# A change to a kernel

A Trainium2 kernel in raw Bass. Each change is traced through the code before it is run; then its result is given, and at the end why.

## The inputs

From the reference program:

~~~python
kernel_name = 'mk_adj_ffn_d1_adj_r2_d91a1e'
~~~

The reference program's inputs, by name, type and shape:

~~~text
x: float32 [1354, 512]
adj: float32 [1354, 1354]
L0_gnn_adj_scaling_factor: float32 []
L0_gnn_weight: float32 [512, 512]
L0_gnn_wgt_alpha: float32 []
L0_gnn_act_alpha: float32 []
L0_gnn_act_alpha2: float32 []
L0_ffn_Wr: float32 [512, 4]
L0_ffn_br: float32 [4]
L0_ffn_ln_g: float32 [4, 512]
L0_ffn_ln_b: float32 [4, 512]
L0_ffn_W_attn: float32 [4, 512, 1536]
L0_ffn_b_attn: float32 [4, 1536]
L0_ffn_W_proj: float32 [4, 512, 512]
L0_ffn_b_proj: float32 [4, 512]
~~~

## The kernel

This version passes the check below. Parts that the changes do not touch are left out, as marked.

~~~python
import concourse.bass as bass
from concourse import mybir
from contextlib import ExitStack
F32 = mybir.dt.float32
F16 = mybir.dt.float16
ALU = mybir.AluOpType
ACT = mybir.ActivationFunctionType
AXX = mybir.AxisListType.X
N, D, E, H = 1354, 512, 4, 16
HD = D // H
P = 128
T = -(-N // P)
TW = [min(P, N - P * t) for t in range(T)]
NP = T * P
QW = 512
NB = -(-N // QW)
BW = [min(QW, N - QW * c) for c in range(NB)]
BT = [list(range(4 * c, min(4 * c + 4, T))) for c in range(NB)]
C = D // P
KC = E * C
G = D // P
HG = P // HD
# ... lines 23 to 28 stand in the diff
LATE = 99512
EPS = 1e-5
MAGIC = 1.5 * 2.0 ** 23
XS = 2.0 ** -10
AS = 2.0 ** 6
MS = 2.0 ** 6
BIG = 2.0 ** 15
SCALE = HD ** -0.5
ROWS = [(c, r) for c in range(NB) for r in BT[0] + (BT[1] if c else []) + (BT[2] if c > 1 else [])]
NR = len(ROWS)
MAXP = [(t, p) for t in range(T) for p in range(t // 4 + 1)]
NM = len(MAXP)
NPC = NM + NB
VSTEPS = NB
# ... lines 43 to 47 left out
def pieces_of(k):
# ... lines 49 to 51 left out
    if k >= PRE:
        j, s = divmod(k - PRE, NR)
        if j < HG - 1:
            for p in range(NPC):
                at = p * 16 // NM if p < NM else 18 + p - NM
# ... lines 57 to 59 left out
def proj_by(k):
    total = NBLK * NMM
# ... lines 62 to 67 left out
    before = 12 * VSTEPS + 4 * (PRE - VSTEPS)
    s = min(k + 1 - PRE, SLOTS)
    return before + (total - before) * s // SLOTS
def blocks_of(k):
    return [n for n in range(NBLK) if proj_by(k - 1) < NMM * (n + 1) <= proj_by(k)]
def max_count(q):
# ... lines 74 to 83 stand in the diff
    ctx = ExitStack()
    with ctx:
        def sb(name, shape, dt):
            return ctx.enter_context(nc.sbuf_tensor(name, shape, dt))
        def sem(name):
            return ctx.enter_context(nc.semaphore(name))
        def carve(arena, at, shape, dt):
            size = 1
            for s in shape:
                size *= s
            nbytes = size * (4 if dt == F32 else 2)
            v = arena[:, at // 2:(at + nbytes) // 2]
            if dt == F32:
                v = v.bitcast(F32)
            if len(shape) == 2:
                v = v.rearrange("p (a b) -> p a b", b=shape[1])
            if len(shape) == 3:
                v = v.rearrange("p (a b c) -> p a b c", b=shape[1], c=shape[2])
            if len(shape) == 4:
                v = v.rearrange("p (a b c d) -> p a b c d", b=shape[1], c=shape[2], d=shape[3])
            return v, at + nbytes
        a_arena = sb("a_arena", [P, 2 * KC * N], F16)
        a_parts, _ = carve(a_arena, 0, [2, KC, N], F16)
        wstage = sb("wstage", [P, KC, P], F32)
        wq_part = sb("wq_part", [P, 2, KC, P], F16)
        ident32 = sb("ident32", [P, P], F32)
        ident16 = sb("ident16", [P, P], F16)
        neg_ident = sb("neg_ident", [P, P], F16)
        mask_k_over_q = sb("mask_k_over_q", [P, 2, P], F16)
        score = sb("score", [P, T, E], F32)
        score_rows = sb("score_rows", [96, N], F16)
        bias_rows = sb("bias_rows", [96, 3 * D], F16)
        bproj_rows = sb("bproj_rows", [96, D], F16)
        max_parts = sb("max_parts", [P, T, NB], F32)
        neg_max = sb("neg_max", [P, T], F32)
        neg_max16 = sb("neg_max16", [P, T], F16)
        s4 = sb("s4", [P, 4], F32)
        lnp = sb("lnp", [P, 2, KC], F32)
        br_sb = sb("br_sb", [P, E], F32)
        wr_sb = sb("wr_sb", [P, C, E], F32)
        stats = sb("stats", [P, 64], F32)
# ... lines 125 to 131 stand in the diff
        o += o % 4
        p_parts, o = carve(late, o, [4, 2, QW], F16)
        p_whole, o = carve(late, o, [2, QW], F32)
# ... lines 135 to 142 stand in the diff
        xm, o = carve(late, o, [2, D], F32)
        early = o
        x1t, o = carve(late, o, [2, D], F32)
        y_t, o = carve(late, o, [D], F32)
        xn_t, o = carve(late, o, [D], F32)
        xnT, o = carve(late, o, [2, C, QW], F32)
        assert o <= LATE, o
        xtmp, o = carve(late, early, [2, D], F32)
        stmp, o = carve(late, o, [2, D], F32)
        wraw, o = carve(late, o, [C * D], F32)
        wtmp, o = carve(late, o, [C * D], F32)
        assert o <= LATE, o
        ADJ_STAGE = 4
        adj_stage, o = carve(a_arena, 0, [ADJ_STAGE, N], F32)
        xqT, o = carve(a_arena, o, [2, C, N], F16)
        xq, o = carve(a_arena, o, [2, 2, D], F16)
        xe, o = carve(a_arena, o, [T, D], F32)
        wint, o = carve(a_arena, o, [C, D], F16)
        ones32, o = carve(a_arena, o, [P], F32)
        assert o <= 4 * KC * N, o
        wp_parts, o = carve(a_arena, 0, [2, KC, D], F16)
        ctxT, o = carve(a_arena, o, [2, 2, C, P], F16)
        x1_in, o = carve(a_arena, o, [2, D], F32)
# ... lines 166 to 173 stand in the diff
        x1_dram = nc.dram_tensor("x1_scratch", (N, D), F32, kind="Internal").ap()
        ps = ctx.enter_context(nc.psum_tensor("ps", [P, 8, QW], F32))
        def bank16(b):
            return ps[:, b, :].bitcast(F16)
        def w_part(i, part, kc):
            return wq_part[:, part, kc, :] if i == 0 else wkv_part[:, i - 1, part, kc, :]
# ... lines 180 to 204 left out
        gnn_done = sem("gnn_done")
        xm_loaded = [sem(f"xm_loaded{i}") for i in range(2)]
        x1_ready = sem("x1_ready")
        x1_stored = [sem(f"x1_stored{i}") for i in range(2)]
        xn_ready = sem("xn_ready")
        xn_transposed = sem("xn_transposed")
        xnT_ready = sem("xnT_ready")
        logits_done = sem("logits_done")
        logits_ready = sem("logits_ready")
        router_exp = sem("router_exp")
        score_ready = sem("score_ready")
        score_transposed = sem("score_transposed")
        score_rows_ready = sem("score_rows_ready")
# ... lines 218 to 225 stand in the diff
        proj_done = sem("proj_done")
        proj_hi = sem("proj_hi")
        proj_lo = sem("proj_lo")
        qk_loaded = [sem(f"qk_loaded{j}") for j in range(HG)]
# ... lines 230 to 260 left out
        def _(sp):
            for dst, src in ((s4[:, :], scal), (lnp[:, 0, :], lng), (lnp[:, 1, :], lnb),
                             (br_sb[:, :], br), (wr_sb[:, :, :], wr)):
                sp.dma_start(dst, src).then_inc(consts_loaded, 16)
            sp.dma_start(wraw, gw).then_inc(wraw_loaded, 16)
# ... lines 266 to 268 left out
            sp.dma_start(xe[:TW[-1], T - 1, :], x[P * (T - 1):N, :]).then_inc(xe_loaded[2], 16)
            for t in range(ADJ_STAGE):
                sp.dma_start(adj_stage[:TW[t], t, :], adjt[P * t:P * t + TW[t], :]).then_inc(adj_loaded[t], 16)
            for q in range(3):
                sp.dma_start(braw[32 * q:32 * q + E, 0:3 * D], ba).then_inc(biases_loaded, 16)
                sp.dma_start(braw[32 * q:32 * q + E, 3 * D:4 * D], bp).then_inc(biases_loaded, 16)
            for t in range(ADJ_STAGE, T):
                sp.wait_ge(adj_lo, t - ADJ_STAGE + 1)
                sp.dma_start(adj_stage[:TW[t], t % ADJ_STAGE, :], adjt[P * t:P * t + TW[t], :])\
                    .then_inc(adj_loaded[t % ADJ_STAGE], 16)
            for t in range(T):
                if t >= 2:
                    sp.wait_ge(x1_ready, t - 1)
                sp.dma_start(xm[:TW[t], t % 2, :], x[P * t:P * t + TW[t], :]).then_inc(xm_loaded[t % 2], 16)
                if t >= 1:
                    sp.wait_ge(x1_ready, t)
                    sp.dma_start(x1_dram[P * (t - 1):P * t, :], x1t[:, (t - 1) % 2, :])\
                        .then_inc(x1_stored[(t - 1) % 2], 16)
            sp.wait_ge(x1_ready, T)
            sp.dma_start(x1_dram[P * (T - 1):N, :], x1t[:TW[-1], (T - 1) % 2, :])\
                .then_inc(x1_stored[(T - 1) % 2], 16)
            def load_stack(j):
                for q, (part_q, part_k) in enumerate(((0, 0), (1, 0), (0, 1))):
# ... lines 292 to 297 stand in the diff
            with sp.Fori(0, G - 1) as g:
                sp.wait_ge(proj_lo, g * NBLK + 2 * NBLK)
                for j in range(HG):
# ... lines 301 to 308 stand in the diff
                sp.dma_start(x1_in[:TW[t], t % 2, :], x1_dram[P * t:P * t + TW[t], :]).then_inc(x1_loaded[t % 2], 16)
                if t >= 1:
                    sp.wait_ge(acc_ready, t)
                    sp.dma_start(out[P * (t - 1):P * t, :], acc[:, (t - 1) % 2, :])\
                        .then_inc(out_stored[(t - 1) % 2], 16)
            sp.wait_ge(acc_ready, T)
            sp.dma_start(out[P * (T - 1):N, :], acc[:TW[-1], (T - 1) % 2, :]).then_inc(out_stored[(T - 1) % 2], 16)
            for i in range(2):
                sp.wait_ge(out_stored[i], 16 * len(range(i, T, 2)))
        @block.gpsimd
        def _(pool):
# ... lines 320 to 346 left out
            def inverse_root(n, w, dst, src):
                pool.wait_ge(var_ready, n + 1)
                pool.tensor_tensor(dst, src, stats[:w, 11:12], ALU.pow).then_inc(rstd_ready, 1)
# ... lines 350 to 353 left out
            for t in range(T):
# ... lines 355 to 357 left out
                pool.tensor_tensor(xq[:TW[t], t % 2, 1], xe[:TW[t], t, :], xq[:TW[t], t % 2, 0],
                                   ALU.subtract).then_inc(xq_ready, 1)
                pool.wait_ge(adj_hi, t + 1)
                pool.tensor_tensor(adj_parts[:TW[t], 1, t, :], adj_stage[:TW[t], t % ADJ_STAGE, :],
                                   adj_parts[:TW[t], 0, t, :], ALU.subtract).then_inc(adj_lo, 1)
            def load_w(s):
                pool.dma_start(wstage[:, :, :], wa[s]).then_inc(w_loaded, 16)
            def split_w(i, s):
                pool.wait_ge(w_loaded, s * 16 + 16)
                dst = wq_part[:, :, :, :] if i == 0 else wkv_part[:, i - 1, :, :, :]
                pool.tensor_tensor(dst[:, 0], wstage[:, :, :], one[:, 0:1].unsqueeze(2).to_broadcast([P, KC, P]),
                                   ALU.mult).then_inc(w_hi, 1)
                pool.wait_ge(w_hi, s + 1)
                pool.tensor_tensor(dst[:, 1], wstage[:, :, :], dst[:, 0], ALU.subtract).then_inc(w_split, 1)
            pool.wait_ge(biases_split, 2)
            load_w(0)
            split_w(0, 0)
            for s in range(MID_STEPS):
                for m, q in ((s, 0), (s - 1, 1)):
# ... lines 377 to 395 stand in the diff
                for i in range(3):
                    pool.wait_ge(w_split, g * 3 + 3 + i)
                    load_w(g * 3 + 3 + i)
                    pool.wait_ge(proj_done, g * NBLK + NB * (i + 1))
                    split_w(i, g * 3 + 3 + i)
            pool.wait_ge(proj_done, G * NBLK)
            for q in range(KC // 4):
                pool.wait_ge(w_split if q == 0 else wp_split, 3 * G if q == 0 else q)
                pool.dma_start(wp_stage, wp[:, 4 * q:4 * q + 4, :]).then_inc(wp_loaded, 16)
                pool.wait_ge(wp_loaded, 16 * q + 16)
                pool.tensor_copy(wp_parts[:, 0, 4 * q:4 * q + 4, :], wp_stage).then_inc(wp_hi, 1)
                pool.wait_ge(wp_hi, q + 1)
                pool.tensor_tensor(wp_parts[:, 1, 4 * q:4 * q + 4, :], wp_stage,
                                   wp_parts[:, 0, 4 * q:4 * q + 4, :], ALU.subtract).then_inc(wp_split, 1)
        @block.scalar
        def _(act):
            act.wait_ge(gnn_scales, 1)
            for s in range(T + 3):
                if s < T:
# ... lines 415 to 418 left out
                    act.activation(xq[:w, s % 2, 0], xe[:w, s, :], ACT.Copy).then_inc(xq_hi, 1)
                    act.wait_ge(adj_scaled, s + 1)
                    act.activation(adj_parts[:w, 0, s, :], adj_stage[:w, s % ADJ_STAGE, :], ACT.Copy)\
                        .then_inc(adj_hi, 1)
                t = s - 1
                if 0 <= t < T:
                    act.wait_ge(xq_transposed, t + 1)
                    act.activation(xqT[:, :, :, P * t:P * t + TW[t]],
                                   bank16(t % 2).rearrange("p (h c n) -> p h c n", h=2, c=C)[:, :, :, :TW[t]],
                                   ACT.Copy).then_inc(xqT_ready, 1)
                t = s - 3
                if t >= 0:
                    act.wait_ge(sup_done, t + 1)
                    if t >= 2:
                        act.wait_ge(sup_read, t - 1)
                    act.activation(stmp[:TW[t], t % 2], ps[:TW[t], 2 + t % 2, :], ACT.Relu,
# ... lines 435 to 441 stand in the diff
                act.wait_ge(logits_ready, m + 1)
                act.activation(tile_stats[:TW[m], m % SR, 8:12], tile_stats[:TW[m], m % SR, 4:8], ACT.Exp,
                               bias=tile_stats[:TW[m], m % SR, 12:13],
                               accum_out=tile_stats[:TW[m], m % SR, 13:14]).then_inc(router_exp, 1)
            def rows(m):
# ... lines 447 to 491 stand in the diff
                        act.wait_ge(v_transposed, g * VSTEPS + k + 1)
                        src = bank16(6 + k % 2).rearrange("p (h t j d) -> p h t j d", h=2, t=4, j=HG)
                        full = [t for t in BT[k] if TW[t] == P]
                        ins = act.activation(v_tiles[:, full[0]:full[-1] + 1, :, 0:HD],
                                             src[:, 0, 0:len(full)], ACT.Copy)
                        if len(full) < len(BT[k]):
                            w = TW[-1]
                            ins = act.activation(v_tiles[:w, T - 1, :, 0:HD], src[:w, 0, len(full)], ACT.Copy)
                        ins.then_inc(v_hi, 1)
                    R = row_of(k)
                    if R is not None:
                        c, r = ROWS[R % NR]
                        q0, q1 = max(QW * c, P * r), QW * c + BW[c]
# ... lines 505 to 508 left out
                        act.activation(p_whole[:kw, R % 2, :q1 - q0], ps[:kw, 2 + R % 2, :q1 - q0], ACT.Exp,
                                       scale=SCALE).then_inc(exp_done, 1)
                    L = row_of(k - 1)
                    if L is not None:
                        c, r = ROWS[L % NR]
                        q0, q1 = max(QW * c, P * r), QW * c + BW[c]
# ... lines 515 to 518 left out
                        act.activation(p_parts[:kw, L % 4, 0, :q1 - q0], p_whole[:kw, L % 2, :q1 - q0],
                                       ACT.Copy).then_inc(p_hi, 1)
                    for q in pieces_of(k):
                        if q % NPC >= NM:
                            j, c = q // NPC, q % NPC - NM
                            act.wait_ge(piece_done, g * HG * NPC + q + 1)
                            act.activation(stack_q[96:97, j, QW * c:QW * c + BW[c]],
# ... lines 526 to 532 stand in the diff
                        n = len(BT[B % NB])
                        act.wait_ge(pv_row_done, g * SLOTS + L + 1)
                        if B >= 2:
                            act.wait_ge(ctx_written, g * HG * NB + B - 1)
                        whole = len([t for t in BT[B % NB] if TW[t] == P])
                        src = ps[:, 6 + B % 2, :n * VW].rearrange("p (t v) -> p t v", v=VW)
                        ins = act.activation(pv_copy[:, B % 2, :whole, :], src[:, :whole], ACT.Copy)
                        if whole < n:
                            ins = act.activation(pv_copy[:TW[-1], B % 2, whole, :], src[:TW[-1], whole], ACT.Copy)
# ... lines 542 to 545 left out
            for m in range(T):
                act.wait_ge(ctx_transposed, m + 1)
                if m >= 2:
                    act.wait_ge(out_done, E * (m - 1))
                act.activation(ctxT[:, m % 2, 0, :, :TW[m]],
                               ps[:, m % 2, :].rearrange("p (c n) -> p c n", c=C)[:, :, :TW[m]],
                               ACT.Copy).then_inc(ctxT_hi, 1)
        @block.vector
        def _(dve):
# ... lines 555 to 571 left out
            V.tensor_scalar(stats[:, 18:19], stats[:, 18:19], s4[:, 0:1], None, ALU.mult).then_inc(gnn_scales, 1)
# ... lines 573 to 593 left out
            V.tensor_tensor(stats[:, 8:9], stats[:, 6:7], stats[:, 6:7], ALU.mult).then_inc(wstat_in, 1)
            dve.wait_ge(wstat_out, 2)
            link(V.tensor_scalar(stats[:, 9:10], ps[:, 5, 0:1], 1.0 / P, stats[:, 5:6], ALU.mult, ALU.add))
            V.tensor_scalar(stats[:, 9:10], stats[:, 9:10], float(D * D) / (D * D - 1), None,
                            ALU.mult).then_inc(var_ready, 1)
# ... lines 599 to 602 left out
            V.tensor_scalar(wint.rearrange("p c n -> p (c n)"), wtmp, MAGIC, MAGIC, ALU.add,
                            ALU.subtract).then_inc(wint_ready, 1)
            dve.wait_ge(biases_loaded, 16 * 6)
            for rows_, at, n in ((bias_rows, 0, 3 * D), (bproj_rows, 3 * D, D)):
# ... lines 607 to 609 left out
                V.tensor_tensor(rows_[64:64 + E, 0:n], braw[64:64 + E, at:at + n], rows_[64:64 + E, 0:n],
                                ALU.subtract).then_inc(biases_split, 1)
# ... lines 612 to 619 left out
            def scale_adj(t):
                dve.wait_ge(adj_loaded[t % ADJ_STAGE], 16 * (t // ADJ_STAGE + 1))
                V.tensor_scalar(adj_stage[:TW[t], t % ADJ_STAGE, :], adj_stage[:TW[t], t % ADJ_STAGE, :],
                                stats[:TW[t], 20:21], None, ALU.mult).then_inc(adj_scaled, 1)
            def quantise_support(t):
# ... lines 625 to 631 left out
                V.tensor_scalar(sup_q[:w, t, :], stmp[:w, t % 2], MAGIC, None, ALU.subtract).then_inc(sup_read, 1)
# ... lines 633 to 642 left out
            def residual(m):
                w, st = TW[m], tile_stats[:TW[m], m % SR, :]
                dve.wait_ge(gnn_done, m + 1)
                dve.wait_ge(xm_loaded[m % 2], 16 * (m // 2 + 1))
                if m >= 2:
                    dve.wait_ge(x1_stored[m % 2], 16 * (m // 2))
                x1 = x1t[:w, m % 2, :]
                V.scalar_tensor_tensor(out=x1, in0=ps[:w, 2 + m % 2, :], scalar=stats[:w, 18:19],
                                       in1=xm[:w, m % 2, :], op0=ALU.mult, op1=ALU.add).then_inc(x1_ready, 1)
# ... lines 652 to 664 left out
            def layernorm_again(m):
# ... lines 666 to 669 left out
                V.tensor_scalar(xn_t[:w], y_t[:w], st[:, 20:21], st[:, 22:23], ALU.subtract,
                                ALU.mult).then_inc(xn_ready, 1)
# ... lines 672 to 674 left out
            def logits(m):
                w, st = TW[m], tile_stats[:TW[m], m % SR, :]
                dve.wait_ge(logits_done, m + 1)
                link(V.scalar_tensor_tensor(out=st[:, 4:8], in0=ps[:w, 5, 0:E], scalar=st[:, 23:24],
                                            in1=st[:, 0:4], op0=ALU.mult, op1=ALU.add))
                V.tensor_reduce(out=st[:, 12:13], in_=st[:, 4:8], axis=AXX, op=ALU.max,
                                negate=True).then_inc(logits_ready, 1)
            def router(m):
                w, st = TW[m], tile_stats[:TW[m], m % SR, :]
                dve.wait_ge(router_exp, m + 1)
                link(V.reciprocal(st[:, 19:20], st[:, 13:14]))
                link(V.tensor_scalar(score[:w, m, :], st[:, 8:12], st[:, 19:20], None, ALU.mult))
                if m >= 2:
                    dve.wait_ge(score_transposed, m - 1)
                V.tensor_copy(sc96[:w, m % 2, 64:64 + E], score[:w, m, :])
# ... lines 690 to 721 stand in the diff
                        dve.wait_ge(v_hi, g * VSTEPS + k + 1)
                        src = bank16(6 + k % 2).rearrange("p (h t j d) -> p h t j d", h=2, t=4, j=HG)
                        full = [t for t in BT[k] if TW[t] == P]
                        ins = V.tensor_copy(v_tiles[:, full[0]:full[-1] + 1, :, HD:2 * HD], src[:, 1, 0:len(full)])
                        if len(full) < len(BT[k]):
# ... lines 727 to 729 left out
                    for q in pieces_of(k):
                        j, p = divmod(q, NPC)
                        if p >= NM:
                            continue
                        t, b = MAXP[p]
                        kw = min(P * t + TW[t], QW * (b + 1)) - QW * b
                        dve.wait_ge(piece_done, g * HG * NPC + q + 1)
                        V.tensor_reduce(out=max_parts[:TW[t], t, b:b + 1], in_=ps[:TW[t], 4 + q % 2, :kw],
                                        axis=AXX, op=ALU.max).then_inc(max_read, 1)
                        if p == NM - 1:
                            dve.wait_ge(max_read, g * HG * NM + (j + 1) * NM)
                            dve.wait_ge(neg_max_ready, g * HG + j)
                            V.tensor_reduce(out=neg_max[:, :], in_=max_parts[:, :, :], axis=AXX, op=ALU.max,
                                            negate=True).then_inc(neg_max_made, 1)
                            dve.wait_ge(neg_max_made, g * HG + j + 1)
                            if j >= 1:
                                dve.wait_ge(max_row_written, g * HG * NB + NB * j)
                            w = TW[-1]
                            V.tensor_scalar(neg_max16[:, 0:T - 1], neg_max[:, 0:T - 1], 1.0 / MS, None, ALU.mult)
                            V.tensor_scalar(neg_max16[:w, T - 1:T], neg_max[:w, T - 1:T], 1.0 / MS, None,
                                            ALU.mult).then_inc(neg_max_ready, 1)
                    L = row_of(k - 1)
                    if L is not None:
                        c, r = ROWS[L % NR]
                        q0, q1 = max(QW * c, P * r), QW * c + BW[c]
                        kw = TW[r]
                        dve.wait_ge(p_hi, g * SLOTS + L + 1)
                        V.tensor_tensor(p_parts[:kw, L % 4, 1, :q1 - q0], p_whole[:kw, L % 2, :q1 - q0],
# ... lines 758 to 764 stand in the diff
                        j, c = divmod(B, NB)
                        n, t0 = len(BT[c]), BT[c][0]
                        whole = len([t for t in BT[c] if TW[t] == P])
                        parts = [(P, 0, whole)] + ([(TW[-1], whole, n)] if whole < n else [])
                        dve.wait_ge(pv_copied, g * HG * NB + B + 1)
                        dve.wait_ge(ctx_written, g * HG * NB + max(B - 1, 0))
# ... lines 771 to 777 left out
                        dve.wait_ge(pv_inv, g * HG * NB + B + 1)
                        dve.wait_ge(pv_sum, g * HG * NB + B + 1)
# ... lines 780 to 788 left out
            def split_ctx(m):
                dve.wait_ge(ctxT_hi, m + 1)
                V.tensor_tensor(ctxT[:, m % 2, 1, :, :TW[m]],
                                ps[:, m % 2, :].rearrange("p (c n) -> p c n", c=C)[:, :, :TW[m]],
                                ctxT[:, m % 2, 0, :, :TW[m]], ALU.subtract).then_inc(ctxT_lo, 1)
            split_ctx(0)
            n = 0
            for m in range(T):
# ... lines 797 to 799 left out
                dve.wait_ge(out_done, E * m + 1)
# ... lines 801 to 806 left out
                for e in range(E):
                    dve.wait_ge(acc_step, n)
                    dve.wait_ge(out_done, E * m + e + 1)
                    V.scalar_tensor_tensor(out=acc[:w, m % 2, :], in0=ps[:w, 2 + e, :],
                                           scalar=score[:w, m, e:e + 1], in1=acc[:w, m % 2, :],
                                           op0=ALU.mult, op1=ALU.add)\
                        .then_inc(acc_ready if e == E - 1 else acc_step, 1)
# ... lines 814 to 817 left out
        def _(pe):
            mm = nc.tensor.matmul
            pe.wait_ge(consts_made, N_CONSTS)
            pe.wait_ge(wstat_in, 1)
            mm(ps[:, 4, 0:2], ones32, stats[:, 2:4], start=True, stop=True).then_inc(wstat_out, 1)
            pe.wait_ge(wstat_in, 2)
            mm(ps[:, 5, 0:1], ones32, stats[:, 8:9], start=True, stop=True).then_inc(wstat_out, 1)
# ... lines 825 to 828 left out
            for s in range(T + 2):
                t = s
                if t < T:
# ... lines 832 to 835 left out
                    for part in range(2):
                        for c in range(C):
                            at = (part * C + c) * P
# ... lines 839 to 853 left out
            def aggregate(m):
# ... lines 855 to 867 left out
                ins.then_inc(gnn_done, 1)
            def transpose_xn(m):
                w = TW[m]
                pe.wait_ge(xn_ready, m + 1)
                if m >= 1:
                    pe.wait_ge(xnT_ready, m)
                for c in range(C):
                    ins = pe.transpose(ps[:, 4, P * c:P * c + w], xn_t[:w, P * c:P * c + P], ident32[:w, :w])
                ins.then_inc(xn_transposed, 1)
            def router_logits(m):
                w = TW[m]
                pe.wait_ge(xnT_ready, m + 1)
# ... lines 880 to 886 stand in the diff
                w = TW[m]
                pe.wait_ge(score_ready, m + 1)
                if m >= 1:
                    pe.wait_ge(score_rows_ready, m)
                pe.transpose(bank16(0)[0:96, 0:w], sc96[:w, m % 2, :], ident16[:w, :w])\
                    .then_inc(score_transposed, 1)
# ... lines 893 to 902 stand in the diff
                                 score[:w, m, e:e + 1].to_broadcast([w, P]), ident32[:w, :w],
# ... lines 904 to 912 stand in the diff
                    transpose_xn(s - 3)
                if 0 <= s - 4 < T:
# ... lines 915 to 944 stand in the diff
                        if k == 0:
                            pe.wait_ge(proj_lo, g * NBLK + NBLK)
                            pe.wait_ge(pv_copied, g * HG * NB)
                        if k == 2:
                            pe.wait_ge(v_hi, g * VSTEPS + 1)
                            pe.wait_ge(v_lo, g * VSTEPS + 1)
                        for part in range(2):
                            for t in BT[k]:
                                at = part * QW + P * (t % 4)
                                ins = pe.transpose(bank16(6 + k % 2)[:TW[t], at:at + P],
                                                   flat[:, part, 2, P * t:P * t + TW[t]], ident16[:, :])
                        ins.then_inc(v_transposed, 1)
                    R = row_of(k)
                    if R is not None:
# ... lines 959 to 963 left out
                        if R % NR == 0:
                            pe.wait_ge(max_row_written, g * HG * NB + NB * (j + 1))
# ... lines 966 to 974 left out
                    for q in pieces_of(k):
                        j, p = divmod(q, NPC)
                        if p == 0:
                            pe.wait_ge(qk_loaded[j], g * 96 + 96)
                        if q >= 2:
                            if (q - 2) % NPC < NM:
                                pe.wait_ge(max_read, g * HG * NM + max_count(q - 1))
                            else:
                                pe.wait_ge(max_row_written, g * HG * NB + row_count(q - 1))
                        if p < NM:
# ... lines 985 to 988 left out
                            ins = mm(ps[:w, 4 + q % 2, :kw], stack_q[0:96, j, P * t:P * t + w],
                                     stack_k[0:96, j, QW * b:QW * b + kw], start=True, stop=True)
                            if on_diagonal:
                                at = P * t - QW * b
                                ins = mm(ps[:w, 4 + q % 2, at:at + w], neg_ident[:w, :w],
                                         mask_k_over_q[:w, 0, :w], start=False, stop=True, skip_group_check=True)
                        else:
                            if p == NM:
                                pe.wait_ge(neg_max_ready, g * HG + j + 1)
                            for t in BT[p - NM]:
                                w = TW[t]
                                ins = mm(ps[0:1, 4 + q % 2, P * (t % 4):P * (t % 4) + w],
                                         neg_max16[:w, t:t + 1], ident16[:w, :w], start=True, stop=True)
# ... lines 1002 to 1008 stand in the diff
                        q0, kw = max(QW * c, P * r), TW[r]
                        B = j * NB + c
                        pe.wait_ge(p_lo, g * SLOTS + L + 1)
                        if L == 0:
                            pe.wait_ge(v_hi, g * VSTEPS + VSTEPS)
                            pe.wait_ge(v_lo, g * VSTEPS + VSTEPS)
                        if r == 0 and B >= 2:
                            pe.wait_ge(pv_copied, g * HG * NB + B - 1)
                        for t in BT[c]:
                            if t < r:
                                continue
                            for part in range(2):
                                ins = mm(ps[:TW[t], 6 + B % 2, VW * (t % 4):VW * (t % 4) + VW],
# ... lines 1022 to 1028 left out
            pe.wait_ge(ctx_written, G * HG * NB)
# ... lines 1030 to 1038 left out
            pe.wait_ge(wp_split, KC // 4)
# ... lines 1040 to 1090 left out
~~~

## The check

Each version is built for the chip and then run in the instruction-level simulator with its race detector on. The run must end, and the outputs must be finite and agree with the reference within bounds. A version can fail by a data race, a semaphore race, a deadlock, NaN or inf, wrong values, a read of memory that it has not written, or a refusal by the build. The simulator fills memory that was never written with NaN and refuses most reads of bytes that still belong to an earlier tile. The race detector takes semaphore waits and drains, with what follows from them, as order. Queue order serves between TensorE's matmuls and transposes, except in the row-tile case below; on another engine it does not order a compute instruction's write after an earlier compute instruction's read, whatever the distance. It also counts as data races, when nothing orders them, two engines on one PSUM bank and 32-partition quadrant, reads included; two matmuls from different row tiles of one tiling mode into one bank and quadrant; and two Pool instructions in which different Q7 cores both read or both write the same 16 partitions, the cores being counted from each operand's start partition. A wait on an engine's compute instruction covers its earlier compute instructions. Most reads of SBUF or PSUM bytes last written under another tensor's name are refused, padding included.

## Change 1, to the kernel above

~~~diff
--- before.py
+++ after.py
@@ -23,6 +23,7 @@
 VW = 2 * HD + 1
 NMM = 3 * KC + 1
 NBLK = 3 * NB
+RING = 4
 SR = 7
 N_CONSTS = 19
 X_LOADS = [(0, T // 2), (T // 2, T - 1)]
@@ -74,10 +75,10 @@
     return q // NPC * NM + min(q % NPC, NM)
 def row_count(q):
     return q // NPC * NB + max(q % NPC - NM, 0)
-MID_STEPS = T - 1 + 7 + 2
-def items_of(s):
-    return [(c, kc) for c in range(NB) for h in range(2) if s == BT[c][-1] + 7 + h
-            for kc in range(KC // 2 * h, KC // 2 * (h + 1))]
+MID_STEPS = T + 7
+HALVES_AT = {T: (0, 0), T + 1: (0, 1), T + 3: (1, 0)}
+TAIL = [("project", 0, 0), ("half", 1, 1), ("project", 0, 1), ("half", 2, 0), ("project", 0, 2), ("half", 2, 1)] \
+    + [("project", c, i) for c in (1, 2) for i in range(3)]
 def root_of(m, q):
     return 2 + (max(2 * m - 1, 0) if q == 0 else min(2 * m + 2, 2 * T - 1))
 def gnn_moe_attention(nc, x, adjt, scal, gw, wr, br, lng, lnb, wa, ba, wp, bp, out):
@@ -125,7 +126,10 @@
         tile_stats = sb("tile_stats", [P, SR, 24], F32)
         x_stats = sb("x_stats", [P, 2, T, 2], F32)
         late = sb("late", [P, LATE // 2], F16)
-        flat, o = carve(late, 0, [2, 3, N], F16)
+        ctx_t, o = carve(late, 0, [T, D], F32)
+        wkv_part, o = carve(late, o, [2, 2, KC, P], F16)
+        flat, o = carve(late, o, [2, 3, N], F16)
+        assert o <= 4 * T * N
         stack_q, o = carve(late, o, [HG, NP], F16)
         stack_k, o = carve(late, o, [HG, NP], F16)
         v_tiles, o = carve(late, o, [T, HG, VW], F16)
@@ -135,8 +139,6 @@
         pv_copy, o = carve(late, o, [2, 4, VW], F32)
         inv_sum, o = carve(late, o, [2, 4], F32)
         ctx_sum, o = carve(late, o, [2, 4, HD], F32)
-        ctx_t, o = carve(late, o, [T, D], F32)
-        wkv_part, o = carve(late, o, [2, 2, KC, P], F16)
         assert o <= LATE, o
         adj_parts, o = carve(late, 0, [2, T, N], F16)
         sup_q, o = carve(late, o, [T, D], F16)
@@ -166,8 +168,12 @@
         acc, o = carve(a_arena, o, [2, D], F32)
         wp_stage = wstage[:, :, :].rearrange("p a b -> p (a b)").rearrange("p (a b) -> p a b", b=D)
         braw = wstage[:, :, :].rearrange("p a b -> p (a b)")
-        u_t = braw[:, 0:2 * QW].rearrange("p (a b) -> p a b", b=QW)
-        as_t = braw[:, 2 * QW:4 * QW].rearrange("p (a b) -> p a b", b=QW)
+        u_t, o = carve(late, 0, [RING, QW], F32)
+        as_t, o = carve(late, o, [RING, QW], F32)
+        xnT_last, o = carve(late, o, [C, BW[2]], F32)
+        assert o <= 4 * T * D
+        def xnT_of(c):
+            return xnT_last if c == 2 else xnT[:, c]
         one = stats[:, 50:51]
         minus_half = sb("minus_half", [P, T], F32)
         sc96, _ = carve(a_arena, 4 * KC * N - 2 * 2 * 96, [2, 96], F16)
@@ -218,8 +224,10 @@
         score_spread = sem("score_spread")
         u_ready = sem("u_ready")
         as_ready = sem("as_ready")
-        a_hi = sem("a_hi")
-        a_lo = sem("a_lo")
+        a_hi_dve = sem("a_hi_dve")
+        a_hi_act = sem("a_hi_act")
+        a_lo_pool = sem("a_lo_pool")
+        a_lo_dve = sem("a_lo_dve")
         w_loaded = sem("w_loaded")
         w_hi = sem("w_hi")
         w_split = sem("w_split")
@@ -292,6 +300,8 @@
                     for stack, i, part in ((stack_q, 0, part_q), (stack_k, 1, part_k)):
                         sp.dma_start(stack[32 * q:32 * q + HD, j, 0:N],
                                      flat[HD * j:HD * j + HD, part, i, :]).then_inc(qk_loaded[j], 16)
+            for i in range(2):
+                sp.wait_ge(x1_stored[i], 16 * len(range(i, T, 2)))
             sp.wait_ge(proj_lo, NBLK)
             for j in range(HG):
                 load_stack(j)
@@ -301,8 +311,6 @@
                     sp.wait_ge(scores_done, g * SLOTS + (j + 1) * NR)
                     load_stack(j)
             sp.wait_ge(proj_done, G * NBLK)
-            for i in range(2):
-                sp.wait_ge(x1_stored[i], 16 * len(range(i, T, 2)))
             for t in range(T):
                 if t >= 2:
                     sp.wait_ge(acc_ready, t - 1)
@@ -377,19 +385,26 @@
                     if 0 <= m < T:
                         inverse_root(root_of(m, q), TW[m], tile_stats[:TW[m], m % SR, 22:23],
                                      tile_stats[:TW[m], m % SR, 21:22])
-                for c, kc in items_of(s):
+            def lo_parts(c, half):
+                for kc in range(half * KC // 2, (half + 1) * KC // 2, 2):
                     n = KC * c + kc
-                    pool.wait_ge(a_hi, n + 1)
-                    pool.tensor_tensor(a_parts[:, 1, kc, QW * c:QW * c + BW[c]], as_t[:, n % 2, :BW[c]],
-                                       a_parts[:, 0, kc, QW * c:QW * c + BW[c]], ALU.subtract).then_inc(a_lo, 1)
-            pool.wait_ge(a_lo, NB * KC)
+                    pool.wait_ge(a_hi_dve, n // 2 + 1)
+                    pool.tensor_tensor(a_parts[:, 1, kc, QW * c:QW * c + BW[c]], as_t[:, n % RING, :BW[c]],
+                                       a_parts[:, 0, kc, QW * c:QW * c + BW[c]], ALU.subtract).then_inc(a_lo_pool, 1)
+            pool.wait_ge(gnn_done, T)
+            for c in range(NB):
+                for half in range(2):
+                    lo_parts(c, half)
+                    if c == 0:
+                        i = half + 1
+                        pool.wait_ge(w_split, i)
+                        load_w(i)
+                        split_w(i, i)
             pool.wait_ge(x1_stored[0], 16 * len(range(0, T, 2)))
             pool.wait_ge(x1_stored[1], 16 * len(range(1, T, 2)))
-            for i in (1, 2):
-                pool.wait_ge(w_split, i)
-                load_w(i)
-                split_w(i, i)
-            pool.wait_ge(w_split, 3)
+            pool.wait_ge(logits_done, T)
+            pool.wait_ge(u_ready, KC * NB)
+            pool.wait_ge(a_lo_pool, KC // 2 * NB)
             step(pool.memset(stack_k[96:97, :, :], MS))
             step(pool.memset(v_tiles[:, :, :, 2 * HD:VW], 1.0))
             with pool.Fori(0, G - 1) as g:
@@ -435,7 +450,7 @@
                                    scale=stats[:TW[t], 17:18]).then_inc(sup_scaled, 1)
             def transposed(m):
                 act.wait_ge(xn_transposed, m + 1)
-                act.activation(xnT[:, m // 4 % 2, :, P * (m % 4):P * (m % 4) + TW[m]],
+                act.activation(xnT_of(m // 4)[:, :, P * (m % 4):P * (m % 4) + TW[m]],
                                ps[:, 4, :].rearrange("p (c n) -> p c n", c=C)[:, :, :TW[m]],
                                ACT.Copy).then_inc(xnT_ready, 1)
             def router(m):
@@ -447,45 +462,49 @@
                 act.wait_ge(score_transposed, m + 1)
                 act.activation(score_rows[:, P * m:P * m + TW[m]],
                                bank16(0)[0:96, 0:TW[m]], ACT.Copy).then_inc(score_rows_ready, 1)
-            def hi_of(n, c, kc):
-                act.wait_ge(xnT_ready, BT[c][-1] + 1)
-                act.wait_ge(as_ready, n + 1)
-                act.activation(a_parts[:, 0, kc, QW * c:QW * c + BW[c]], as_t[:, n % 2, :BW[c]],
-                               ACT.Copy).then_inc(a_hi, 1)
-            act.wait_ge(w_split, 1)
+            def expert_inputs(c, half):
+                def hi_part(kc):
+                    n = KC * c + kc
+                    act.wait_ge(as_ready, n + 1)
+                    act.activation(a_parts[:, 0, kc, QW * c:QW * c + BW[c]], as_t[:, n % RING, :BW[c]],
+                                   ACT.Copy).then_inc(a_hi_act, 1)
+                last = (half + 1) * KC // 2
+                for kc in range(half * KC // 2, last):
+                    n = KC * c + kc
+                    if n >= RING:
+                        act.wait_ge(as_ready, n - RING + 1)
+                    act.activation(u_t[:, n % RING, :BW[c]], xnT_of(c)[:, kc % C, :BW[c]], ACT.Identity,
+                                   scale=lnp[:, 0, kc:kc + 1], bias=lnp[:, 1, kc:kc + 1]).then_inc(u_ready, 1)
+                    if kc % 2 == 0 and kc > half * KC // 2:
+                        hi_part(kc - 1)
+                hi_part(last - 1)
+            def proj_evac(g, n, bank, first=False):
+                i, c = divmod(n, NB)
+                if i < 2 and not first:
+                    for j in range(HG):
+                        act.wait_ge(qk_loaded[j], g * 96)
+                act.activation(flat[:, 0, i, QW * c:QW * c + BW[c]], ps[:, bank, :BW[c]],
+                               ACT.Copy).then_inc(proj_hi, 1)
             for s in range(MID_STEPS):
-                items = items_of(s)
-                for c, kc in items:
-                    n = KC * c + kc
-                    if n >= 2:
-                        act.wait_ge(as_ready, n - 1)
-                    act.activation(u_t[:, n % 2, :BW[c]], xnT[:, c % 2, kc % C, :BW[c]], ACT.Identity,
-                                   scale=lnp[:, 0, kc:kc + 1], bias=lnp[:, 1, kc:kc + 1]).then_inc(u_ready, 1)
-                    if (c, kc) != items[0]:
-                        hi_of(n - 1, c, kc - 1)
-                if items:
-                    hi_of(KC * c + kc, c, kc)
                 if 0 <= s - 3 < T:
                     transposed(s - 3)
                 if 0 <= s - 5 < T:
                     router(s - 5)
                 if 0 <= s - 7 < T:
                     rows(s - 7)
-            def proj_evac(first, g, n):
-                i, c = divmod(n, NB)
-                act.wait_ge(proj_done, g * NBLK + n + 1)
-                if i < 2 and not first:
-                    for j in range(HG):
-                        act.wait_ge(qk_loaded[j], g * 96)
-                if n >= 2:
-                    act.wait_ge(proj_lo, g * NBLK + n - 1)
-                act.activation(flat[:, 0, i, QW * c:QW * c + BW[c]], ps[:, n % 2, :BW[c]],
-                               ACT.Copy).then_inc(proj_hi, 1)
+                if s in HALVES_AT:
+                    act.wait_ge(gnn_done, T)
+                    expert_inputs(*HALVES_AT[s])
+            b = 0
+            for what, c, q in TAIL:
+                if what == "half":
+                    expert_inputs(c, q)
+                else:
+                    act.wait_ge(proj_done, b + 1)
+                    proj_evac(0, NB * q + c, 2 + b % 2, first=True)
+                    b += 1
             act.wait_ge(x1_stored[0], 16 * len(range(0, T, 2)))
             act.wait_ge(x1_stored[1], 16 * len(range(1, T, 2)))
-            act.wait_ge(a_lo, NB * KC)
-            for n in range(NBLK):
-                proj_evac(True, 0, n)
             def group(g, with_proj):
                 for k in range(STEPS):
                     if k < VSTEPS:
@@ -526,7 +545,8 @@
                                            ps[0:1, 4 + q % 2, :BW[c]], ACT.Copy).then_inc(max_row_written, 1)
                     if with_proj:
                         for n in blocks_of(k):
-                            proj_evac(False, g + 1, n)
+                            act.wait_ge(proj_done, g * NBLK + NBLK + n + 1)
+                            proj_evac(g + 1, n, n % 2)
                     L = row_of(k - 3)
                     if L is not None and (L % NR == NR - 1 or ROWS[L % NR][0] != ROWS[L % NR + 1][0]):
                         B = L // NR * NB + ROWS[L % NR][0]
@@ -690,32 +710,56 @@
                 link(V.tensor_copy(sc96[:w, m % 2, 0:E], score[:w, m, :]))
                 V.tensor_tensor(sc96[:w, m % 2, 32:32 + E], score[:w, m, :], sc96[:w, m % 2, 0:E],
                                 ALU.subtract).then_inc(score_ready, 1)
+            def expert_inputs(c, half):
+                def lo_part(kc):
+                    n = KC * c + kc
+                    dve.wait_ge(a_hi_act, n // 2 + 1)
+                    V.tensor_tensor(a_parts[:, 1, kc, QW * c:QW * c + BW[c]], as_t[:, n % RING, :BW[c]],
+                                    a_parts[:, 0, kc, QW * c:QW * c + BW[c]], ALU.subtract).then_inc(a_lo_dve, 1)
+                last = (half + 1) * KC // 2
+                for kc in range(half * KC // 2, last):
+                    n = KC * c + kc
+                    dve.wait_ge(u_ready, n + 1)
+                    if kc % C == 0:
+                        dve.wait_ge(score_spread, E * c + kc // C + 1)
+                    if n >= RING:
+                        dve.wait_ge(a_lo_dve if n % 2 else a_lo_pool, (n - RING) // 2 + 1)
+                    V.tensor_tensor(as_t[:, n % RING, :BW[c]], u_t[:, n % RING, :BW[c]],
+                                    ps[:, 6 + kc // C % 2, :BW[c]], ALU.mult).then_inc(as_ready, 1)
+                    if kc % 2 == 0:
+                        if kc > half * KC // 2:
+                            lo_part(kc - 1)
+                        dve.wait_ge(as_ready, n + 1)
+                        V.tensor_copy(a_parts[:, 0, kc, QW * c:QW * c + BW[c]], as_t[:, n % RING, :BW[c]])\
+                            .then_inc(a_hi_dve, 1)
+                lo_part(last - 1)
+            def proj_evac(g, n, bank):
+                i, c = divmod(n, NB)
+                V.tensor_tensor(flat[:, 1, i, QW * c:QW * c + BW[c]], ps[:, bank, :BW[c]],
+                                flat[:, 0, i, QW * c:QW * c + BW[c]], ALU.subtract).then_inc(proj_lo, 1)
             for s in range(MID_STEPS):
+                if 0 <= s - 5 < T:
+                    logits(s - 5)
+                if 0 <= s - 6 < T:
+                    router(s - 6)
                 if s < T:
                     residual(s)
                 if 0 <= s - 2 < T:
                     layernorm_again(s - 2)
                 if 0 <= s - 1 < T:
                     layernorm(s - 1)
-                if 0 <= s - 5 < T:
-                    logits(s - 5)
-                if 0 <= s - 6 < T:
-                    router(s - 6)
-                for c, kc in items_of(s):
-                    n = KC * c + kc
-                    dve.wait_ge(u_ready, n + 1)
-                    dve.wait_ge(score_spread, E * c + kc // C + 1)
-                    if n >= 2:
-                        dve.wait_ge(a_lo, n - 1)
-                    V.tensor_tensor(as_t[:, n % 2, :BW[c]], u_t[:, n % 2, :BW[c]],
-                                    ps[:, 6 + kc // C % 2, :BW[c]], ALU.mult).then_inc(as_ready, 1)
-            def proj_evac(g, n):
-                i, c = divmod(n, NB)
-                dve.wait_ge(proj_hi, g * NBLK + n + 1)
-                V.tensor_tensor(flat[:, 1, i, QW * c:QW * c + BW[c]], ps[:, n % 2, :BW[c]],
-                                flat[:, 0, i, QW * c:QW * c + BW[c]], ALU.subtract).then_inc(proj_lo, 1)
-            for n in range(NBLK):
-                proj_evac(0, n)
+                if s in HALVES_AT:
+                    expert_inputs(*HALVES_AT[s])
+            b = 0
+            for what, c, q in TAIL:
+                if what == "half":
+                    expert_inputs(c, q)
+                else:
+                    dve.wait_ge(proj_hi, b + 1)
+                    proj_evac(0, NB * q + c, 2 + b % 2)
+                    b += 1
+            dve.wait_ge(x1_stored[0], 16 * len(range(0, T, 2)))
+            dve.wait_ge(x1_stored[1], 16 * len(range(1, T, 2)))
             def group(g, with_proj):
                 for k in range(STEPS):
                     if k < VSTEPS:
@@ -758,7 +802,8 @@
                                         p_parts[:kw, L % 4, 0, :q1 - q0], ALU.subtract).then_inc(p_lo, 1)
                     if with_proj:
                         for n in blocks_of(k):
-                            proj_evac(g + 1, n)
+                            dve.wait_ge(proj_hi, g * NBLK + NBLK + n + 1)
+                            proj_evac(g + 1, n, n % 2)
                     L = row_of(k - 4)
                     if L is not None and (L % NR == NR - 1 or ROWS[L % NR][0] != ROWS[L % NR + 1][0]):
                         B = L // NR * NB + ROWS[L % NR][0]
@@ -880,7 +925,7 @@
                 if m >= 1:
                     pe.wait_ge(logits_ready, m)
                 for c in range(C):
-                    ins = mm(ps[:w, 5, 0:E], xnT[:, m // 4 % 2, c, P * (m % 4):P * (m % 4) + w], wr_sb[:, c, :],
+                    ins = mm(ps[:w, 5, 0:E], xnT_of(m // 4)[:, c, P * (m % 4):P * (m % 4) + w], wr_sb[:, c, :],
                              start=(c == 0), stop=(c == C - 1))
                 ins.then_inc(logits_done, 1)
             def transpose_score(m):
@@ -893,10 +938,8 @@
             def spread_scores(c, half):
                 pe.wait_ge(score_ready, BT[c][-1] + 1)
                 for e in (2 * half, 2 * half + 1):
-                    if half:
-                        pe.wait_ge(as_ready, KC * c + C * (e - 1))
-                    elif c:
-                        pe.wait_ge(as_ready, KC * c)
+                    if E * c + e >= 2:
+                        pe.wait_ge(as_ready, C * (E * c + e - 1))
                     for m in BT[c]:
                         w = TW[m]
                         ins = mm(ps[:, 6 + e % 2, P * (m % 4):P * (m % 4) + w],
@@ -904,9 +947,6 @@
                                  start=True, stop=True)
                     ins.then_inc(score_spread, 1)
             for s in range(MID_STEPS):
-                for c in range(NB):
-                    if 0 <= s - BT[c][-1] - 7 < 2:
-                        spread_scores(c, s - BT[c][-1] - 7)
                 if s < T:
                     aggregate(s)
                 if 0 <= s - 3 < T:
@@ -915,30 +955,34 @@
                     router_logits(s - 4)
                 if 0 <= s - 7 < T:
                     transpose_score(s - 7)
-            def project(g, q):
-                n, mi = divmod(q, NMM)
+                if s in HALVES_AT:
+                    spread_scores(*HALVES_AT[s])
+            def project(n, mi, bank, bias_at):
                 i, c = divmod(n, NB)
-                dst = ps[:, n % 2, :BW[c]]
-                if mi == 0:
-                    if c == 0:
-                        pe.wait_ge(w_split, g * 3 + i + 1)
-                    if n >= 2:
-                        pe.wait_ge(proj_lo, g * NBLK + n - 1)
+                dst = ps[:, bank, :BW[c]]
                 if mi < 3 * KC:
                     kc, (part_w, part_a) = mi // 3, ((0, 0), (0, 1), (1, 0))[mi % 3]
-                    mm(dst, w_part(i, part_w, kc), a_parts[:, part_a, kc, QW * c:QW * c + BW[c]],
-                       start=(mi == 0), stop=False)
-                else:
-                    at = i * P if isinstance(g, int) and g == 0 else g * 3 * P + i * P
-                    mm(dst, bias_rows[0:96, bass.ds(at, P)], score_rows[0:96, QW * c:QW * c + BW[c]],
-                       start=False, stop=True).then_inc(proj_done, 1)
+                    return mm(dst, w_part(i, part_w, kc), a_parts[:, part_a, kc, QW * c:QW * c + BW[c]],
+                              start=(mi == 0), stop=False)
+                return mm(dst, bias_rows[0:96, bass.ds(bias_at, P)], score_rows[0:96, QW * c:QW * c + BW[c]],
+                          start=False, stop=True).then_inc(proj_done, 1)
             pe.wait_ge(biases_split, 2)
-            pe.wait_ge(score_rows_ready, T)
-            for n in range(NBLK):
-                if n < NB:
-                    pe.wait_ge(a_lo, KC * (n + 1))
-                for q in range(NMM * n, NMM * n + NMM):
-                    project(0, q)
+            b = 0
+            for what, c, q in TAIL:
+                if what == "half":
+                    spread_scores(c, q)
+                    continue
+                if c == 0:
+                    pe.wait_ge(w_split, q + 1)
+                if q == 0:
+                    pe.wait_ge(a_lo_pool, KC // 2 * (c + 1))
+                    pe.wait_ge(a_lo_dve, KC // 2 * (c + 1))
+                    pe.wait_ge(score_rows_ready, BT[c][-1] + 1)
+                if b >= 2:
+                    pe.wait_ge(proj_lo, b - 1)
+                for mi in range(NMM):
+                    project(NB * q + c, mi, 2 + b % 2, q * P)
+                b += 1
             def group(g, with_proj):
                 for k in range(STEPS):
                     if k < VSTEPS:
@@ -1002,7 +1046,12 @@
                         ins.then_inc(piece_done, 1)
                     if with_proj:
                         for q in range(proj_by(k - 1), proj_by(k)):
-                            project(g + 1, q)
+                            n, mi = divmod(q, NMM)
+                            if mi == 0 and n % NB == 0:
+                                pe.wait_ge(w_split, g * 3 + 3 + n // NB + 1)
+                            if mi == 0 and n >= 2:
+                                pe.wait_ge(proj_lo, g * NBLK + NBLK + n - 1)
+                            project(n, mi, n % 2, g * 3 * P + 3 * P + n // NB * P)
                     L = row_of(k - 2)
                     if L is not None:
                         j, (c, r) = L // NR, ROWS[L % NR]
~~~

### Trace

1. The diff, hunk by hunk.
 - Constants: RING = 4; MID_STEPS goes from T+8 to T+7; items_of is replaced by HALVES_AT and TAIL.
 - Late arena: ctx_t and wkv_part move to the front, flat follows them, then the stacks. u_t, as_t (4 slots) and xnT_last are carved at byte 0.
 - Semaphores: a_hi becomes a_hi_dve/a_hi_act, and a_lo becomes a_lo_pool/a_lo_dve.
 - SP: the x1_stored waits move before load_stack.
 - Pool: lo parts for even kc come after the mid loop, weight loads 1 and 2 sit between them, and new waits precede the memsets.
 - ACT, DVE: expert halves and TAIL evacuation from banks 2 and 3.
 - PE: spread waits are rewritten; the first projection runs in TAIL order, and later ones keep block order.

2. Space. Here N=1354, T=11, NB=3, BW=512,512,330, KC=16, NBLK=9. ctx_t is 22528 bytes; wkv_part ends at 38912 and flat at 55160, against a limit of 4·11·1354=59576. Then stack_q 66424, stack_k 77688, v_tiles 83408, p_parts 91600, p_whole 95696, pv_copy 97776, inv_sum 97808, ctx_sum 98832, below 99512. The ring: u_t 8192, as_t 16384, xnT_last 21664, below 22528. Every assert holds.

3. Does xnT_last, over adj_parts, get written while aggregation still reads? ACT writes it first in transposed(8) at s=11, ahead of its gnn_done wait. It waits `act.wait_ge(xn_transposed, m + 1)`, which is 9. On PE transpose_xn(8) is issued at s=11, after aggregate(10) at s=10, and the wait covers PE's earlier instructions. The adj_parts reads are finished. u_t comes after `act.wait_ge(gnn_done, T)`, and as_t follows u_ready. wkv_part is written by Pool after `pool.wait_ge(gnn_done, T)`. These reuses are ordered.

4. Can the mid loop lock? Pool starts lo_parts only after its own loop, whose last root is (10,1), number 23, at s=11. DVE at s=11 runs layernorm_again(9) and layernorm(10), then expert_inputs(0,0). At n=4 that waits a_lo_pool ≥ 1. The var_ready increments inside residual and layernorm are left out, but Pool's order (s,0),(s-1,1) matches residual(s) and layernorm(s-1), both issued on DVE before the half. ACT at s=11 needs xn_transposed 9, logits_ready 7 and score_transposed 5. PE reaches transpose_score(4) before spread_scores(0,0), and DVE issues logits(6) before its half. No cycle shows.

5. Ring counts. ACT writes u slot n%4 after as_ready n-3, so the product of n-4 has been read. DVE overwrites as_t slot n%4 after the lo part of n-4: even n=4 waits a_lo_pool 1, odd n=5 waits a_lo_dve 1, and n=47 waits a_lo_dve 22 (n=43 is the 22nd odd). The hi part of n-4 precedes its lo part by a_hi_dve or a_hi_act. ACT hi_part(kc-1) waits as_ready n+1. DVE lo_part(n) waits a_hi_act n//2+1: n=1 gives 1, n=47 gives 24. Counts agree.

6. Spread banks 6 and 7. For x=E·c+e the wait is as_ready ≥ 4(x-1): x=2 gives 4, x=4 gives 12, x=11 gives 40. Each says that spread x-2 has been consumed. At s=14 x=5 needs 16, which DVE reaches at s=12. Consistent.

7. sc96 sits at bytes 86272..86656 of a_arena, inside a_parts[1,15], columns 1162 to 1353, so block c=2. DVE writes that in half (2,1), after score_spread 12. PE's transpose_score(10) at s=17 is ahead of that spread in the queue and so is covered.

8. TAIL on PE: b=0,1,2 are (c=0; i=0,1,2), b=3,4,5 are c=1, b=6,7,8 are c=2. `project(NB * q + c, mi, 2 + b % 2, q * P)` uses banks 2,3,2,... Bank 2 was last read by residual(10), which precedes the DVE increments behind `pe.wait_ge(a_lo_dve, ...)`. From b=2 on proj_lo b-1 guards reuse. ACT waits proj_done b+1 and DVE proj_hi b+1, so evacuation follows the new order.

9. Who else counts proj_done? Pool's group loop, unchanged: `pool.wait_ge(proj_done, g * NBLK + NB * (i + 1))` and then `split_w(i, g * 3 + 3 + i)`. In the old i-major order, proj_done 3 meant that blocks n=0,1,2, all of i=0, were done with wq_part. In the c-major order proj_done 3 means only that c=0 is done for i=0,1,2. Blocks b=3 (c=1, i=0) and b=6 (c=2, i=0) still read `wq_part[:, part, kc, :]`.

10. Does something else hold Pool until b=6 completes? Trip g=0, i=0: Pool waits w_split 3 (met by split_w(2,2)), load_w(3), proj_done 3, w_loaded 64, then writes wq_part[:,0] and next wq_part[:,1]. Before the loop it waited x1_stored, logits_done 11, u_ready 48 and a_lo_pool 24. u_ready 48 and a_lo_pool 24 come from half (2,1), which PE's spread_scores(2,1) feeds before b=3 is issued. None implies b=3 or b=6. In the other direction PE at b=3 waits only a_lo_pool 16, a_lo_dve 16, score_rows_ready 8, proj_lo 2 and, as c=1, no w_split. b=6 waits a_lo 24, score_rows_ready 11 and proj_lo 5. Neither depends on Pool's fourth split.

11. So the write of wq_part by Pool and the matmul reads of b=3 and b=6 are unordered. The Trainium skill's architecture page says that engines run in parallel and are ordered only by semaphores, so this is a real hazard. For i=1 the wait of 6 likewise leaves b=7 reading wkv_part[:,0]. For i=2 the wait is 9 and closes. Later groups project in i-major order through blocks_of/proj_by, so only g=0 is exposed.

12. Values: b=6 lies 147 matmuls (b=3 to b=5) after the last spread, while Pool needs the rest of half (2,1), one weight load and two memsets, so group 1's weights probably also spoil Q for columns 1024 and up. That would be a consequence of the same fault.

13. Remaining places. Stack loads wait x1_stored and proj_lo 9, so x1t and sup_q are free. The memset of v_tiles over xn_t and the start of xnT[:,0] follows logits_done 11 and u_ready 48. Banks 2 and 3 return to scores after proj_lo 9 through qk_loaded. These close.

14. Weighing: no deadlock, space or unwritten-read fault was found. The reordered first projection leaves Pool's proj_done threshold meaning something else, and the missing order on wq_part exists on every schedule. The forecast is a data race between Pool's split_w(0, 3) and PE's projection of blocks c=1 and c=2 with i=0, with wrong values behind it.

Verdict before the run: it fails with a data race (chance of passing: 4 in 100).

### Result

The version failed with a data race.

~~~text
RaceCondition: Single-core race (core 0)
WRITE(wq_part) without proper synchronization with prior op READ(wq_part) which is PE instruction #716, but this WRITE is only synchronized with PE instructions through #714.
Prior Instruction I-6092 :  PE Matmult out=[dt.float32@ps_set+1536:[[4096, 128], [1, 512]]] in=[dt.float16@a_arena_set+22176:[[43328, 128], [1, 512]], dt.float16@wq_part_set:[[4096, 128], [1, 128]]] start_tensor_calc=False stop_tensor_calc=False tile_size=(128, 128) tile_position=(0, 0) 
Current Instruction I-501 :  PL TensorTensor wait:S[w_loaded]>=R[Pool_tmp_498] out=[dt.float16@wq_part_set:[[4096, 128], [1, 2048]]] in=[dt.float32@wstage_set:[[2048, 128], [1, 2048]], dt.float32@stats_set+50:[[64, 128], [0, 16], [0, 128]]] op=AluOpType.mult  update:S[w_hi]++1
Prior Instruction Traceback:
  File 
~~~

## Trying a fix

Steps 9 to 11 found this fault. PE #716 writes `ps` at 1536, bank 3, and reads `a_arena` at 22176 (part 1, kc 0, column 512): block b=3, c=1, i=0. Pool's WRITE is the hi part of `split_w(0, 3)`. The c-major first projection needs thresholds 7, 8, 9.

~~~diff
--- before.py
+++ after.py
@@ -412,5 +412,5 @@
                     pool.wait_ge(w_split, g * 3 + 3 + i)
                     load_w(g * 3 + 3 + i)
-                    pool.wait_ge(proj_done, g * NBLK + NB * (i + 1))
+                    pool.wait_ge(proj_done, g * NBLK + NBLK - 2 + i)
                     split_w(i, g * 3 + 3 + i)
             pool.wait_ge(proj_done, G * NBLK)
~~~

Counts 7, 8 and 9 follow b=6, 7 and 8, the last readers of each weight in trip 0. In later trips they exceed the i-major 3, 6, 9 by 4, 2 and 0, so they remain sufficient. No lock is expected: projection g finishes before PE's trip g asks for the next weights, and blocks b=3 to 8 need no fourth split. The main risk is a hidden fault in the group loops, which the race kept from view. Chance of passing: 86 in 100.

The patched version passed the check.

The run confirms that the patched wait closes the race and that no second fault shows in the simulator; it was not run on a chip. The patch cures the fault with real completion waits. In trips 1 and 2 it orders more than it must: the splits for i=0 and i=1 wait for 4 and 2 blocks more than the i-major order needs.

## Why change 1 failed

The deciding rule is from the Trainium skill's architecture page: engines run in parallel, and only semaphores order them. A wait for a count of PE's blocks covers the last reader only if PE issues that reader no later than the block whose increment brings the count.

Before the change the i-major order gave that: counts 3, 6 and 9 each closed one weight. After the change a chip could multiply group 0's remaining Q blocks by group 1's weights (not run).

The trace in hindsight. The forecast was right. Steps 9 and 10 decided it, and both hold: what a count covers, and that none of Pool's earlier waits implies the later blocks.

Step 11's second exposure, b=7 on `wkv_part[:, 0]`, was not reported; the patched version removes it with the count of 8. Step 12's spoiled Q columns were a guess and not run; the count of 7 removes their cause. Step 4 leaned on left-out var_ready increments, and step 13 partly on left-out score waits; the pass of the patched version supports both in the simulator only.

To carry over. When a change reorders the blocks that increment one counting semaphore, recheck every unchanged wait on it: list which blocks a count now covers, and whether each access that the wait has to follow is covered by it or ordered by another wait.
